# A change to a kernel

A Trainium2 kernel in raw Bass. Each change is traced through the code before it is run; then its result is given, and at the end why.

## The kernel

This version passes the check below. Lines that stand in the diff are not repeated here, as marked.

~~~python
from contextlib import ExitStack
import concourse.bass as bass
from concourse import mybir
F32 = mybir.dt.float32
F16 = mybir.dt.float16
BF16 = mybir.dt.bfloat16
I32 = mybir.dt.int32
U32 = mybir.dt.uint32
ALU = mybir.AluOpType
ACT = mybir.ActivationFunctionType
# ... lines 11 to 33 stand in the diff
    tiles = batch // P
# ... lines 35 to 60 stand in the diff
        def ps(name, shape):
            return ctx.enter_context(nc.psum_tensor(name, shape, F32))
        def sem(name):
# ... lines 64 to 85 stand in the diff
        w1 = sb("w1", [P, len(k1), n_h1])
        w2 = sb("w2", [P, m1, n_h2])
        w3 = sb("w3", [P, m2])
# ... lines 89 to 151 stand in the diff
        @block.gpsimd
# ... lines 153 to 254 stand in the diff
                    else:
# ... lines 256 to 437 stand in the diff
    from concourse import mybir
# ... lines 439 to 453 stand in the diff
~~~

## The check

Each version is built for the chip and then run in the instruction-level simulator with its race detector on. The run must end, and the outputs must be finite and agree with the reference within bounds. A version can fail by a data race, a semaphore race, a deadlock, NaN or inf, wrong values, a read of memory that it has not written, or a refusal by the build. The simulator fills memory that was never written with NaN and refuses most reads of bytes that still belong to an earlier tile.

## Change 1, to the kernel above

~~~diff
--- before.py
+++ after.py
@@ -11,23 +11,31 @@
 P = 128
 DMA = 16
 FEATURES = 27
-GROUP = 4
-LOOKED_UP = [range(0, 9, 3), range(14, 20, 3)]
-GATHERED = [range(1, 13, 3), range(2, 14, 3), range(9, 21, 3), range(13, 25, 3), range(23, 27), range(20, 22)]
-FIRST = ["u0", "u1", "u2", "g0", "u3", "g1", "u4", "g2", "g3", "u5", "u6", "g4"]
-LAST_LOOK_UP = 3
-KEEP_WARM = 10
-ONEHOT_ACT = (2, 3)
+D = 128
+LOOKED = [0, 3, 6, 9, 14, 17, 20, 21, 23]
+GATHERED = [[1, 2, 4, 5], [7, 8, 10, 11], [12, 13, 15, 16], [18, 19, 22], [24, 25, 26]]
+FEATURE_AT = [*LOOKED, *(f for group in GATHERED for f in group)]
+CHUNKS = 8
+VOCAB = P * CHUNKS
+N_LOOK = len(LOOKED)
+N_GATHER = FEATURES - N_LOOK
+GROUPS = len(GATHERED)
+RING = 2
 SIDE = FEATURES - 1
-PER_BANK = 16
-CHUNKS = 8
+SLOTS = 32
+WEIGHTS = SLOTS + SIDE
+QUARTERS = 4
+STEPS = 8
+ORDER = [
+    "T9", "D0.0", "D0.1", "D0.2", "D0.3", "T10", "Z0",
+    "D1.0", "V0", "D1.1", "H0", "D1.2", "I0", "D1.3", "Y0", "T11", "Z1", "T12", "V1", "T13", "H1", "T14", "I1",
+    "D2.0", "Y1", "D2.1", "D2.2", "D2.3", "T15", "Z2", "T16", "V2", "H2", "T17", "I2", "T18", "Y2", "T19",
+    "D3.0", "D3.1", "D3.2", "D3.3", "Z3", "V3", "H3", "I3", "Y3",
+]
 def pair_of(i):
     return i * (i - 1) // 2
-def span(group):
-    return slice(group[0], group[-1] + 1, group.step)
-def build(nc, dense_ctx, ids, tables, W_top1, b_top1, W_top2, b_top2, W_top3, y):
+def build(nc, dense_ctx, ids_rows, ids_look, tbl_look, tables, W_top1, b_top1, W_top2, b_top2, W_top3, y):
     batch, n_dense = dense_ctx.shape
-    d = tables[0].shape[1]
     n_in, n_h1 = W_top1.shape
     n_h2 = W_top2.shape[1]
     pairs = pair_of(FEATURES)
@@ -35,26 +43,11 @@
     k1 = [(k, min(P, n_in - k)) for k in range(0, n_in, P)]
     m1, m2 = n_h1 // P, n_h2 // P
     half1 = m1 // 2
-    zt_cut = len(k1) - 1
-    k_last = k1[-1][1]
-    rounds = P // PER_BANK
-    half_rounds = rounds // 2
-    assert m2 == 2 and d == P and n_in == pairs + n_dense
-    looked_groups = [*LOOKED_UP, GATHERED[-1]]
-    looked = [f for group in looked_groups for f in group]
-    gathered = [f for group in GATHERED for f in group]
-    n_look = len(looked) - len(GATHERED[-1])
-    assert sorted(looked[:n_look] + gathered) == list(range(FEATURES))
-    rows = tables[looked[0]].shape[0]
-    assert all(tables[f].shape[0] == rows for f in looked) and rows % CHUNKS == 0 and rows <= 2048
-    V = rows // CHUNKS
-    V16 = V // 16 * 16
-    dve_banks = (len(GATHERED) + 1) // 2
-    act_banks = len(GATHERED) // 2
-    n_tables = len(looked)
-    last_group = len(GATHERED) - 1
-    group_of = [g for g, group in enumerate(looked_groups) for _ in group]
-    place_of = [n for group in looked_groups for n in range(len(group))]
+    assert n_in == pairs + n_dense and m2 == 2 and m1 == 4 and tiles == 4
+    def turned_by_dve(n):
+        return n > N_LOOK and n % 2 == 0
+    def turned_before(n, dve):
+        return sum(turned_by_dve(x) == dve for x in range(n))
     with ExitStack() as ctx:
         def sb(name, shape, dt=F32):
             return ctx.enter_context(nc.sbuf_tensor(name, shape, dt))
@@ -64,22 +57,20 @@
             return ctx.enter_context(nc.semaphore(name))
         ident = sb("ident", [P, P])
         ident16 = sb("ident16", [P, P], F16)
-        vocab_col = sb("vocab_col", [V, CHUNKS], I32)
-        vocab = sb("vocab", [V, CHUNKS, P], F16)
+        vocab_col = sb("vocab_col", [P, CHUNKS], I32)
+        vocab = sb("vocab", [P, CHUNKS, P], F16)
         ids_all = sb("ids_all", [P, tiles, FEATURES], I32)
-        ids16 = sb("ids16", [P, n_tables, tiles], F16)
-        vocab_bias = sb("vocab_bias", [V, CHUNKS])
-        one = sb("one", [V, 1])
-        distance = sb("distance", [V, CHUNKS, P], F16)
-        ids_row = sb("ids_row", [V, n_tables, batch], F16)
-        onehot = sb("onehot", [V, n_tables, CHUNKS, P], BF16)
-        tbl = sb("tbl", [V, n_tables, CHUNKS, d])
-        rest = sb("rest", [V, n_tables, CHUNKS, d])
-        third = sb("third", [V, n_tables, CHUNKS, d], BF16)
-        X = sb("X", [P, 2, len(gathered), d])
-        ET = sb("ET", [P, P, FEATURES])
-        G = sb("G", [SIDE, SIDE, P])
-        Z = sb("Z", [P, n_in])
+        ids_l = sb("ids_l", [N_LOOK, batch], I32)
+        ids16 = sb("ids16", [N_LOOK, batch], F16)
+        ids_row = sb("ids_row", [P, N_LOOK, batch], F16)
+        tbl = sb("tbl", [P, N_LOOK, CHUNKS, D])
+        rest = sb("rest", [P, RING, CHUNKS, D])
+        third = sb("third", [P, RING, CHUNKS, D], BF16)
+        onehot = sb("onehot", [P, RING, CHUNKS, batch], BF16)
+        X = sb("X", [P, 2, N_GATHER, D])
+        ET = sb("ET", [P, batch, SLOTS])
+        G = sb("G", [SIDE, 2, SIDE, P])
+        Z = sb("Z", [P, 2, n_in])
         ZT = sb("ZT", [P, len(k1), P])
         h1T = sb("h1T", [P, m1, P])
         h2T = sb("h2T", [P, m2, P])
@@ -89,63 +80,46 @@
         b1 = sb("b1", [P, m1])
         b2 = sb("b2", [P, m2])
         y_sb = sb("y_sb", [P, tiles])
-        ps_x = [ps(f"ps_x{i}", [P, GROUP, P]) for i in range(2)]
-        ps_l = [ps(f"ps_l{i}", [P, GROUP, P]) for i in range(2)]
-        ps_g = [ps(f"ps_g{i}", [P, GROUP, P]) for i in range(2)]
-        ps_m = [ps(f"ps_m{i}", [P, GROUP, P]) for i in range(2)]
-        ps_z = ps_m[0][:, :, :].rearrange("p a b -> p (a b)")
-        ps_zt = ps_m
-        ps_h1 = ps_g
-        ps_h2 = ps_m
-        ps_y = ps_g[0]
-        ps_look = [*ps_l, ps_x[last_group % 2]]
-        ps_ids = [*ps_x, *ps_l, *ps_g, ps_m[0]]
+        ps_l = [ps(f"ps_l{i}", [P, batch]) for i in range(2)]
+        ps_x = [ps(f"ps_x{i}", [P, 4, P]) for i in range(2)]
+        ps_g = [ps(f"ps_g{i}", [P, 512]) for i in range(2)]
+        ps_m = [ps(f"ps_m{i}", [P, 4, P]) for i in range(2)]
+        ps_ids = [*ps_g, *ps_l]
         def high(x):
             return x.bitcast(BF16)[:, 1::2]
         ident_zero, ident_ready, ident16_ready = sem("ident_zero"), sem("ident_ready"), sem("ident16_ready")
         numbered, vocab_ready = sem("numbered"), sem("vocab_ready")
-        ids_in, ids16_ready = sem("ids_in"), sem("ids16_ready")
-        bias_ready = sem("bias_ready")
-        ids_spread = sem("ids_spread")
-        row_ready = sem("row_ready")
-        tbl_in = [sem(f"tbl_in{k}") for k in range(n_tables)]
-        rest_ready, third_ready = sem("rest_ready"), sem("third_ready")
-        onehot_ready = [sem(f"onehot_ready{k}") for k in range(n_tables)]
-        distance_ready = sem("distance_ready")
-        looked_up = [sem(f"looked_up{k}") for k in range(n_look)]
-        x_in = [[sem(f"x_in{b}{g}") for g in range(len(GATHERED))] for b in range(2)]
-        dense_in, w1_in, w2_in, small_in = sem("dense_in"), sem("w1_in"), sem("w2_in"), sem("small_in")
-        turned = [sem(f"turned{g}") for g in range(len(GATHERED))]
-        et_x = [sem("et_x_dve"), sem("et_x_act")]
-        et_l = [sem("et_l_dve"), sem("et_l_act")]
-        dots = sem("dots")
-        g_dve, g_act = sem("g_dve"), sem("g_act")
-        z_laid = sem("z_laid")
-        z_kept = sem("z_kept")
-        z_turned = sem("z_turned")
-        zt_dve, zt_act = sem("zt_dve"), sem("zt_act")
-        h1_done = sem("h1_done")
-        h1_dve, h1_act = sem("h1_dve"), sem("h1_act")
-        h2_done = sem("h2_done")
-        h2_dve, h2_act = sem("h2_dve"), sem("h2_act")
+        ids_in, look_in, ids16_ready = sem("ids_in"), sem("look_in"), sem("ids16_ready")
+        ids_spread, row_ready = sem("ids_spread"), sem("row_ready")
+        tbl_in = [sem(f"tbl_in{f}") for f in range(N_LOOK)]
+        rest_ready, third_ready, onehot_ready = sem("rest_ready"), sem("third_ready"), sem("onehot_ready")
+        looked_up, et_l = sem("looked_up"), sem("et_l")
+        edge_ready = sem("edge_ready")
+        x_in = [[sem(f"x_in{b}{g}") for g in range(GROUPS)] for b in range(2)]
+        turned = sem("turned")
+        et_x_dve, et_x_act = sem("et_x_dve"), sem("et_x_act")
+        dense_in, w1_in, w2_in, small_in = [sem("dense_in0"), sem("dense_in1")], sem("w1_in"), sem("w2_in"), sem("small_in")
+        dots, g_dve, g_act = sem("dots"), sem("g_dve"), sem("g_act")
+        z_laid, z_kept, z_turned, zt_kept = sem("z_laid"), sem("z_kept"), sem("z_turned"), sem("zt_kept")
+        h1_done, h1_dve, h1_act = sem("h1_done"), sem("h1_dve"), sem("h1_act")
+        h2_done, h2_dve, h2_act = sem("h2_done"), sem("h2_dve"), sem("h2_act")
         y_done, y_kept, y_out = sem("y_done"), sem("y_kept"), sem("y_out")
         dense_tiles = dense_ctx.rearrange("(p t) c -> t p c", t=tiles)
         block = ctx.enter_context(nc.Block())
         @block.sync
         def _(sp):
-            sp.dma_start(ids_all[:, :, :], ids.rearrange("(p t) f -> p t f", t=tiles)).then_inc(ids_in, DMA)
-            for k, f in enumerate(looked):
-                table = tables[f].rearrange("(v c) d -> v (c d)", c=CHUNKS)
-                to = tbl[:, k, :, :].rearrange("v c d -> v (c d)")
-                sp.dma_start(to[0:V16, :], table[0:V16, :]).then_inc(tbl_in[k], DMA)
-                sp.dma_start(to[V16:V, :], table[V16:V, :]).then_inc(tbl_in[k], DMA)
-            sp.dma_start(Z[:, pairs:n_in], dense_tiles[0, :, :]).then_inc(dense_in, DMA)
+            sp.dma_start(ids_all[:, :, :], ids_rows.rearrange("(p t) f -> p t f", t=tiles)).then_inc(ids_in, DMA)
+            sp.dma_start(ids_l[:, :], ids_look).then_inc(look_in, DMA)
+            for f in range(N_LOOK):
+                sp.dma_start(tbl[:, f, :, :].rearrange("v c d -> v (c d)"), tbl_look[f, :, :]).then_inc(tbl_in[f], DMA)
+            for t in range(2):
+                sp.dma_start(Z[:, t, pairs:n_in], dense_tiles[t, :, :]).then_inc(dense_in[t], DMA)
             for c, (k, kn) in enumerate(k1):
                 sp.dma_start(w1[0:kn, c, :], W_top1[k:k + kn, :]).then_inc(w1_in, DMA)
             sp.dma_start(w2[:, :, :], W_top2.rearrange("(c p) n -> p c n", p=P)).then_inc(w2_in, DMA)
-            with sp.Fori(1, tiles) as t:
-                sp.wait_ge(z_turned, t)
-                sp.dma_start(Z[:, pairs:n_in], dense_tiles[t, :, :]).then_inc(dense_in, DMA)
+            for t in range(2, tiles):
+                sp.wait_ge(z_turned, t - 1)
+                sp.dma_start(Z[:, t % 2, pairs:n_in], dense_tiles[t, :, :]).then_inc(dense_in[t % 2], DMA)
             sp.wait_ge(y_kept, tiles)
             sp.dma_start(y.rearrange("(p t) o -> p (t o)", t=tiles), y_sb[:, :]).then_inc(y_out, DMA)
             sp.wait_ge(y_out, DMA)
@@ -153,102 +127,105 @@
         def _(pool):
             pool.memset(ident[:, :], 0.0).then_inc(ident_zero, 1)
             pool.iota(vocab_col[:, :], pattern=[[1, CHUNKS]], base=0, channel_multiplier=CHUNKS).then_inc(numbered, 1)
-            pool.memset(one[:, :], 1.0).then_inc(numbered, 1)
             pool.wait_ge(ident_zero, 1)
             pool.affine_select(out=ident[:, :], in_=ident[:, :], compare_op=ALU.not_equal, fill=1.0,
                                base=0, pattern=[[-1, P]], channel_multiplier=1).then_inc(ident_ready, 1)
             pool.wait_ge(ids_in, DMA)
             for t in range(tiles):
-                q = 0
-                for g, group in enumerate(GATHERED if t else GATHERED[:-1]):
+                at = 0
+                for g, group in enumerate(GATHERED):
                     if t >= 2:
-                        pool.wait_ge(turned[g], t - 1)
+                        pool.wait_ge(turned, (t - 2) * GROUPS + g + 1)
                     for f in group:
                         pool.indirect_dma_start(
-                            out=X[:, t % 2, q, :], out_offset=None, in_=tables[f][:, :],
+                            out=X[:, t % 2, at, :], out_offset=None, in_=tables[f][:, :],
                             in_offset=bass.IndirectOffsetOnAxis(ap=ids_all[:, t, f:f + 1].bitcast(U32), axis=0),
                         ).then_inc(x_in[t % 2][g], DMA)
-                        q += 1
+                        at += 1
         @block.tensor
         def _(pe):
-            def look_up(k, half, t):
-                g, n = group_of[k], place_of[k]
-                if half == 0:
-                    if n == 0 and t:
-                        pe.wait_ge(et_l[g], t)
-                    if k == n_look:
-                        pe.wait_ge(et_x[last_group % 2], last_group // 2)
+            def spread_ids(f):
+                if f >= len(ps_ids):
+                    pe.wait_ge(row_ready, f - len(ps_ids) + 1)
+                pe.matmul(ps_ids[f % len(ps_ids)][:, 0:batch], ident16[0:N_LOOK, f:f + 1].to_broadcast([N_LOOK, P]),
+                          ids16[:, :], start=True, stop=True).then_inc(ids_spread, 1)
+            def look_up(f):
+                if f >= 2:
+                    pe.wait_ge(et_l, f - 1)
+                pe.wait_ge(third_ready, f + 1)
+                pe.wait_ge(onehot_ready, f + 1)
+                slot = f % RING
+                for c in range(CHUNKS):
+                    parts = (high(tbl[:, f, c, :]), high(rest[:, slot, c, :]), third[:, slot, c, :])
+                    for n, part in enumerate(parts):
+                        last = pe.matmul(ps_l[f % 2][:, :], part, onehot[:, slot, c, :],
+                                         start=(c == 0 and n == 0), stop=(c == CHUNKS - 1 and n == 2))
+                last.then_inc(looked_up, 1)
+            def turn(n):
+                t, g = divmod(n, GROUPS)
+                size = len(GATHERED[g])
+                at = sum(len(x) for x in GATHERED[:g])
+                pe.wait_ge(x_in[t % 2][g], (t // 2 + 1) * DMA * size)
+                if n >= 2:
+                    if turned_by_dve(n - 2):
+                        pe.wait_ge(et_x_dve, turned_before(n - 1, True))
+                    else:
+                        pe.wait_ge(et_x_act, turned_before(n - 1, False))
+                for x in range(size):
+                    last = pe.transpose(ps_x[n % 2][:, x, :], X[:, t % 2, at + x, :], ident[:, :])
+                last.then_inc(turned, 1)
+            def products(t, r):
+                e = t * QUARTERS + r
+                if r == 0:
                     if t == 0:
-                        pe.wait_ge(third_ready, k + 1)
-                    pe.wait_ge(onehot_ready[k], t + 1)
-                for c in range(half * CHUNKS // 2, (half + 1) * CHUNKS // 2):
-                    for part, values in enumerate((high(tbl[:, k, c, :]), high(rest[:, k, c, :]), third[:, k, c, :])):
-                        last = pe.matmul(ps_look[g][:, n, :], values, onehot[:, k, c, :],
-                                         start=(c == 0 and part == 0), stop=(c == CHUNKS - 1 and part == 2))
-                if half and k < n_look:
-                    last.then_inc(looked_up[k], 1)
-                elif half and k == n_tables - 1:
-                    last.then_inc(turned[last_group], 1)
-            def turn(g, t):
-                group = GATHERED[g]
-                q = sum(len(x) for x in GATHERED[:g])
-                loads = t // 2 + 1 if t % 2 or g < last_group else t // 2
-                pe.wait_ge(x_in[t % 2][g], loads * DMA * len(group))
-                before = t * (dve_banks, act_banks)[g % 2] + g // 2
-                if before:
-                    pe.wait_ge(et_x[g % 2], before)
-                for n in range(len(group)):
-                    last = pe.transpose(ps_x[g % 2][:, n, :], X[:, t % 2, q + n, :], ident[:, :])
-                last.then_inc(turned[g], 1)
-            def products(t):
-                todo = [(k, half) for k in range(n_look) for half in range(2)] if t + 1 < tiles else []
-                def look_up_next():
-                    if todo:
-                        look_up(*todo.pop(0), t + 1)
-                def fill_wait():
-                    look_up_next()
-                    if t + 1 == tiles:
-                        for _ in range(KEEP_WARM):
-                            pe.matmul(ps_l[0][:, 0, :], ident16[:, :], ident16[:, :], start=True, stop=True)
-                look_up_next()
-                pe.wait_ge(et_x[0], (t + 1) * dve_banks)
-                pe.wait_ge(et_x[1], (t + 1) * act_banks)
-                pe.wait_ge(et_l[0], t + 1)
-                pe.wait_ge(et_l[1], t + 1)
+                        pe.wait_ge(et_l, N_LOOK)
+                        pe.wait_ge(edge_ready, 1)
+                    pe.wait_ge(et_x_dve, turned_before((t + 1) * GROUPS, True))
+                    pe.wait_ge(et_x_act, turned_before((t + 1) * GROUPS, False))
+                if e >= 2:
+                    pe.wait_ge(g_dve, 2 * (e - 1))
+                    pe.wait_ge(g_act, 2 * (e - 1))
+                for n in range(STEPS):
+                    for h in range(2):
+                        first = t * P + 64 * h + 2 * (r * STEPS + n)
+                        two = ET[:, first:first + 2, :]
+                        last = pe.matmul(ps_g[e % 2][64 * h:64 * h + WEIGHTS, n * 2 * SIDE:(n + 1) * 2 * SIDE],
+                                         two.rearrange("d s f -> d (s f)")[:, 0:WEIGHTS], two[:, :, 1:FEATURES],
+                                         start=True, stop=True)
+                last.then_inc(dots, 1)
+            def lay(t):
+                pe.wait_ge(g_dve, 2 * QUARTERS * (t + 1))
+                pe.wait_ge(g_act, 2 * QUARTERS * (t + 1))
                 if t:
+                    pe.wait_ge(h2_act, t)
+                out = ps_m[0][:, :, :].rearrange("p a b -> p (a b)")
+                for i in range(1, FEATURES):
+                    last = pe.transpose(out[:, pair_of(i):pair_of(i + 1)], G[0:i, t % 2, i - 1, :], ident[0:i, 0:i])
+                last.then_inc(z_laid, 1)
+            def turn_z(t):
+                pe.wait_ge(z_kept, t + 1)
+                pe.wait_ge(dense_in[t % 2], (t // 2 + 1) * DMA)
+                if t:
+                    pe.wait_ge(h2_dve, t)
+                for c, (k, kn) in enumerate(k1):
+                    last = pe.transpose(ps_m[1][0:kn, c, :], Z[:, t % 2, k:k + kn], ident[:, :])
+                last.then_inc(z_turned, 1)
+            def first_layer(t):
+                pe.wait_ge(zt_kept, t + 1)
+                if t == 0:
+                    pe.wait_ge(w1_in, len(k1) * DMA)
+                else:
                     pe.wait_ge(y_kept, t)
-                for r in range(rounds):
-                    if r >= 2:
-                        pe.wait_ge((g_dve, g_act)[r % 2], t * half_rounds + r // 2)
-                    bank = ps_g[r % 2][:, :, :].rearrange("p a b -> p (a b)")
-                    for n in range(PER_BANK):
-                        p = r * PER_BANK + n
-                        last = pe.matmul(bank[0:SIDE, n * SIDE:(n + 1) * SIDE], ET[:, p, 0:SIDE],
-                                         ET[:, p, 1:FEATURES], start=True, stop=True)
-                    last.then_inc(dots, 1)
-                fill_wait()
-                pe.wait_ge(g_dve, (t + 1) * half_rounds)
-                pe.wait_ge(g_act, (t + 1) * half_rounds)
-                for i in range(1, FEATURES):
-                    last = pe.transpose(ps_z[:, pair_of(i):pair_of(i + 1)], G[0:i, i - 1, :], ident[0:i, 0:i])
-                last.then_inc(z_laid, 1)
-                fill_wait()
-                pe.wait_ge(z_kept, t + 1)
-                pe.wait_ge(dense_in, (t + 1) * DMA)
-                for c, (k, kn) in enumerate(k1):
-                    bank, slot = (ps_zt[0], c) if c < zt_cut else (ps_zt[1], 0)
-                    last = pe.transpose(bank[0:kn, slot, :], Z[:, k:k + kn], ident[:, :])
-                last.then_inc(z_turned, 1)
-                fill_wait()
-                pe.wait_ge(zt_dve, t + 1)
-                pe.wait_ge(zt_act, t + 1)
                 for m in range(m1):
                     for c, (k, kn) in enumerate(k1):
-                        last = pe.matmul(ps_h1[1 - m // half1][:, m % half1, :], w1[0:kn, c, m * P:(m + 1) * P],
-                                         ZT[0:kn, c, :], start=(c == 0), stop=(c == len(k1) - 1))
+                        last = pe.matmul(ps_l[m // half1][:, (m % half1) * P:(m % half1 + 1) * P],
+                                         w1[0:kn, c, m * P:(m + 1) * P], ZT[0:kn, c, :],
+                                         start=(c == 0), stop=(c == len(k1) - 1))
                     if m % half1 == half1 - 1:
                         last.then_inc(h1_done, 1)
-                look_up_next()
+            def second_layer(t):
+                if t == 0:
+                    pe.wait_ge(w2_in, DMA)
                 for half in range(2):
                     if half == 0:
                         pe.wait_ge(h1_act, (t + 1) * half1)
@@ -256,182 +233,176 @@
                         pe.wait_ge(h1_dve, (t + 1) * half1)
                     for m in range(m2):
                         for c in range(half * half1, (half + 1) * half1):
-                            last = pe.matmul(ps_h2[1 - m][:, 0, :], w2[:, c, m * P:(m + 1) * P], h1T[:, c, :],
+                            last = pe.matmul(ps_m[m][:, 0, :], w2[:, c, m * P:(m + 1) * P], h1T[:, c, :],
                                              start=(c == 0), stop=(c == m1 - 1))
                         if half:
                             last.then_inc(h2_done, 1)
-                look_up_next()
+            def third_layer(t):
+                if t == 0:
+                    pe.wait_ge(small_in, 3 * DMA)
                 pe.wait_ge(h2_act, t + 1)
                 pe.wait_ge(h2_dve, t + 1)
                 for c in range(m2):
-                    last = pe.matmul(ps_y[:, 0, 0:1], h2T[:, c, :], w3[:, c:c + 1],
-                                     start=(c == 0), stop=(c == m2 - 1))
+                    last = pe.matmul(ps_l[0][:, 0:1], h2T[:, c, :], w3[:, c:c + 1], start=(c == 0), stop=(c == m2 - 1))
                 last.then_inc(y_done, 1)
-                look_up_next()
-                return todo
             pe.wait_ge(ident16_ready, 1)
-            pe.wait_ge(ids16_ready, len(looked_groups))
-            for k in range(n_tables):
-                for t in range(tiles):
-                    last = pe.matmul(ps_ids[k][0:V, t, :], ids16[:, k, t:t + 1].to_broadcast([P, V]), ident16[:, :],
-                                     start=True, stop=True)
-                last.then_inc(ids_spread, 1)
-            pe.wait_ge(row_ready, n_tables)
+            pe.wait_ge(ids16_ready, 1)
+            for f in range(N_LOOK):
+                spread_ids(f)
+            pe.wait_ge(row_ready, N_LOOK)
             pe.wait_ge(ident_ready, 1)
-            for step in FIRST:
-                if step[0] == "u":
-                    look_up(int(step[1:]), 0, 0)
-                    look_up(int(step[1:]), 1, 0)
+            for f in range(N_LOOK):
+                look_up(f)
+                turn(f)
+            for step in ORDER:
+                stage, t, r = step[0], int(step[1:].split(".")[0]), int(step.split(".")[-1]) if "." in step else 0
+                if stage == "T":
+                    turn(t)
+                elif stage == "D":
+                    products(t, r)
+                elif stage == "Z":
+                    lay(t)
+                elif stage == "V":
+                    turn_z(t)
+                elif stage == "H":
+                    first_layer(t)
+                elif stage == "I":
+                    second_layer(t)
                 else:
-                    turn(int(step[1:]), 0)
-            pe.wait_ge(w1_in, len(k1) * DMA)
-            pe.wait_ge(w2_in, DMA)
-            pe.wait_ge(small_in, 3 * DMA)
-            left = products(0)
-            for t in range(1, tiles):
-                for g in range(len(GATHERED)):
-                    turn(g, t)
-                    share = -(-len(left) // (LAST_LOOK_UP - g + 1)) if 1 <= g <= LAST_LOOK_UP else 0
-                    for _ in range(share):
-                        look_up(*left.pop(0), t)
-                left = products(t)
-        def et_part(group, bank):
-            return ET[:, :, span(group)].rearrange("d p f -> d f p"), bank[:, 0:len(group), :]
-        def g_round(r):
-            to = G[:, :, r * PER_BANK:(r + 1) * PER_BANK].rearrange("j i p -> j p i")
-            bank = ps_g[r % 2][:, :, :].rearrange("p a b -> p (a b)")
-            return to, bank[0:SIDE, 0:PER_BANK * SIDE].rearrange("j (p i) -> j p i", i=SIDE)
+                    third_layer(t)
+        def et_part(n):
+            t, g = divmod(n, GROUPS)
+            size = len(GATHERED[g])
+            at = N_LOOK + sum(len(x) for x in GATHERED[:g])
+            to = ET[:, t * P:(t + 1) * P, at:at + size].rearrange("d p f -> d f p")
+            return to, ps_x[n % 2][:, 0:size, :]
+        def g_part(t, r, q):
+            to = G[:, t % 2, :, 32 * q + r * STEPS:32 * q + (r + 1) * STEPS].rearrange("j i p -> j p i")
+            bank = ps_g[(t * QUARTERS + r) % 2][32 * q:32 * q + SIDE, 0:STEPS * 2 * SIDE]
+            bank = bank.rearrange("j (p s i) -> j p s i", s=2, i=SIDE)
+            return to, bank[:, :, q % 2, :]
         @block.vector
         def _(dve):
-            def make_onehot(k, t):
-                shape = [V, CHUNKS, P]
-                mine = ids_row[:, k, bass.ds(t * P, P)].unsqueeze(1).to_broadcast(shape)
-                dve.tensor_tensor(onehot[:, k, :, :], mine, vocab[:, :, :], ALU.is_equal).then_inc(onehot_ready[k], 1)
-            def cut(k):
-                def flat(x):
-                    return x[:, k, :, :].rearrange("v c d -> v (c d)")
-                dve.wait_ge(tbl_in[k], 2 * DMA)
-                dve.tensor_tensor(flat(rest), flat(tbl), high(flat(tbl)), ALU.subtract).then_inc(rest_ready, 1)
-                dve.wait_ge(rest_ready, k + 1)
-                dve.tensor_tensor(flat(third), flat(rest), high(flat(rest)), ALU.subtract).then_inc(third_ready, 1)
-            def keep_looked_up(t):
-                dve.wait_ge(looked_up[len(LOOKED_UP[0]) - 1], t + 1)
-                dve.tensor_copy(*et_part(LOOKED_UP[0], ps_l[0])).then_inc(et_l[0], 1)
-            def keep_gathered(g, t):
-                dve.wait_ge(turned[g], t + 1)
-                dve.tensor_copy(*et_part(GATHERED[g], ps_x[0])).then_inc(et_x[0], 1)
-            def make_next_first(t):
-                dve.wait_ge(looked_up[0], t + 1)
-                make_onehot(0, t + 1)
-            def products(t, more):
-                for r in range(0, rounds, 2):
-                    dve.wait_ge(dots, t * rounds + (r + 1))
-                    dve.tensor_copy(*g_round(r)).then_inc(g_dve, 1)
-                    if more:
-                        for k in range(1 + (n_look - 1) * (r // 2) // half_rounds,
-                                       1 + (n_look - 1) * (r // 2 + 1) // half_rounds):
-                            dve.wait_ge(looked_up[k], t + 1)
-                            make_onehot(k, t + 1)
+            def cut(f):
+                def flat(x, at):
+                    return x[:, at, :, :].rearrange("v c d -> v (c d)")
+                slot = f % RING
+                dve.wait_ge(tbl_in[f], DMA)
+                if f >= RING:
+                    dve.wait_ge(looked_up, f - RING + 1)
+                dve.tensor_tensor(flat(rest, slot), flat(tbl, f), high(flat(tbl, f)), ALU.subtract).then_inc(rest_ready, 1)
+                dve.wait_ge(rest_ready, f + 1)
+                dve.tensor_tensor(flat(third, slot), flat(rest, slot), high(flat(rest, slot)), ALU.subtract) \
+                   .then_inc(third_ready, 1)
+            def make_onehot(f):
+                dve.wait_ge(row_ready, f + 1)
+                shape = [P, CHUNKS, tiles, P]
+                mine = ids_row[:, f, :].rearrange("v (t p) -> v t p", p=P).unsqueeze(1).to_broadcast(shape)
+                to = onehot[:, f % RING, :, :].rearrange("v c (t p) -> v c t p", p=P)
+                dve.tensor_tensor(to, mine, vocab[:, :, :].unsqueeze(2).to_broadcast(shape), ALU.is_equal) \
+                   .then_inc(onehot_ready, 1)
+            def keep_turned(n):
+                dve.wait_ge(turned, n + 1)
+                dve.tensor_copy(*et_part(n)).then_inc(et_x_dve, 1)
+            def keep_products(t, r):
+                dve.wait_ge(dots, t * QUARTERS + r + 1)
+                if r == 0 and t >= 2:
+                    dve.wait_ge(z_laid, t - 1)
+                for q in range(2):
+                    dve.tensor_copy(*g_part(t, r, q)).then_inc(g_dve, 1)
+            def keep_z(t):
                 dve.wait_ge(z_laid, t + 1)
-                dve.tensor_copy(Z[:, 0:pairs], ps_z[:, 0:pairs]).then_inc(z_kept, 1)
-                dve.wait_ge(z_turned, t + 1)
-                dve.tensor_copy(ZT[:, 0:zt_cut, :], ps_zt[0][:, 0:zt_cut, :]).then_inc(zt_dve, 1)
+                if t >= 2:
+                    dve.wait_ge(z_turned, t - 1)
+                dve.tensor_copy(Z[:, t % 2, 0:pairs], ps_m[0][:, :, :].rearrange("p a b -> p (a b)")[:, 0:pairs]) \
+                   .then_inc(z_kept, 1)
+            def keep_h1(t):
                 dve.wait_ge(h1_done, t * 2 + 2)
                 for m in range(half1, m1):
-                    dve.tensor_scalar(h1T[:, m, :], ps_h1[0][:, m - half1, :], b1[:, m:m + 1], 0.0, ALU.add, ALU.max) \
-                       .then_inc(h1_dve, 1)
+                    dve.tensor_scalar(h1T[:, m, :], ps_l[1][:, (m - half1) * P:(m - half1 + 1) * P], b1[:, m:m + 1], 0.0,
+                                      ALU.add, ALU.max).then_inc(h1_dve, 1)
+            def keep_h2(t):
                 dve.wait_ge(h2_done, t * m2 + 2)
-                dve.tensor_scalar(h2T[:, 1, :], ps_h2[0][:, 0, :], b2[:, 1:2], 0.0, ALU.add, ALU.max) \
-                   .then_inc(h2_dve, 1)
-                if more:
-                    keep_looked_up(t + 1)
+                dve.tensor_scalar(h2T[:, 1, :], ps_m[1][:, 0, :], b2[:, 1:2], 0.0, ALU.add, ALU.max).then_inc(h2_dve, 1)
+            def keep_y(t):
                 dve.wait_ge(y_done, t + 1)
-                dve.tensor_copy(y_sb[:, bass.ds(t, 1)], ps_y[:, 0, 0:1]).then_inc(y_kept, 1)
-            dve.wait_ge(ids_in, DMA)
-            k = 0
-            for group in looked_groups:
-                dve.tensor_copy(ids16[:, k:k + len(group), :],
-                                ids_all[:, :, span(group)].rearrange("p t f -> p f t")).then_inc(ids16_ready, 1)
-                k += len(group)
+                dve.tensor_copy(y_sb[:, t:t + 1], ps_l[0][:, 0:1]).then_inc(y_kept, 1)
+            dve.memset(ET[:, 0:batch:2, FEATURES:SLOTS], 0.0).then_inc(edge_ready, 1)
             dve.wait_ge(ident_ready, 1)
             dve.tensor_copy(ident16[:, :], ident[:, :]).then_inc(ident16_ready, 1)
+            dve.wait_ge(look_in, DMA)
+            dve.tensor_copy(ids16[:, :], ids_l[:, :]).then_inc(ids16_ready, 1)
             dve.wait_ge(vocab_ready, 1)
-            for k in range(n_tables):
-                cut(k)
-                if k not in ONEHOT_ACT:
-                    dve.wait_ge(row_ready, k + 1)
-                    make_onehot(k, 0)
-            make_next_first(0)
+            for f in range(N_LOOK):
+                cut(f)
+                make_onehot(f)
             dve.wait_ge(small_in, 3 * DMA)
-            products(0, True)
-            with dve.Fori(1, tiles - 1) as t:
-                keep_gathered(0, t)
-                make_next_first(t)
-                for g in range(2, len(GATHERED), 2):
-                    keep_gathered(g, t)
-                products(t, True)
-            for g in range(0, len(GATHERED), 2):
-                keep_gathered(g, tiles - 1)
-            products(tiles - 1, False)
+            for step in ORDER:
+                stage, t, r = step[0], int(step[1:].split(".")[0]), int(step.split(".")[-1]) if "." in step else 0
+                if stage == "T":
+                    if turned_by_dve(t):
+                        keep_turned(t)
+                elif stage == "D":
+                    keep_products(t, r)
+                elif stage == "Z":
+                    keep_z(t)
+                elif stage == "H":
+                    keep_h1(t)
+                elif stage == "I":
+                    keep_h2(t)
+                elif stage == "Y":
+                    keep_y(t)
         @block.scalar
         def _(act):
-            def keep_looked_up(g, t):
-                act.wait_ge(looked_up[len(LOOKED_UP[0]) - 1 if g == 0 else n_look - 1], t + 1)
-                act.copy(*et_part(LOOKED_UP[g], ps_l[g])).then_inc(et_l[g], 1)
-            def keep_gathered(g, t):
-                act.wait_ge(turned[g], t + 1)
-                act.copy(*et_part(GATHERED[g], ps_x[g % 2])).then_inc(et_x[g % 2], 1)
-            def products(t):
-                for r in range(1, rounds, 2):
-                    act.wait_ge(dots, t * rounds + (r + 1))
-                    act.copy(*g_round(r)).then_inc(g_act, 1)
+            def keep_looked_up(f):
+                act.wait_ge(looked_up, f + 1)
+                act.copy(ET[:, :, f], ps_l[f % 2][:, :]).then_inc(et_l, 1)
+            def keep_turned(n):
+                act.wait_ge(turned, n + 1)
+                act.copy(*et_part(n)).then_inc(et_x_act, 1)
+            def keep_products(t, r):
+                act.wait_ge(dots, t * QUARTERS + r + 1)
+                if r == 0 and t >= 2:
+                    act.wait_ge(z_laid, t - 1)
+                for q in range(2, 4):
+                    act.copy(*g_part(t, r, q)).then_inc(g_act, 1)
+            def keep_zt(t):
                 act.wait_ge(z_turned, t + 1)
-                act.copy(ZT[0:k_last, zt_cut, :], ps_zt[1][0:k_last, 0, :]).then_inc(zt_act, 1)
+                act.copy(ZT[:, :, :], ps_m[1][:, 0:len(k1), :]).then_inc(zt_kept, 1)
+            def keep_h1(t):
                 act.wait_ge(h1_done, t * 2 + 1)
                 for m in range(half1):
-                    act.activation(h1T[:, m, :], ps_h1[1][:, m, :], ACT.Relu, bias=b1[:, m:m + 1]).then_inc(h1_act, 1)
+                    act.activation(h1T[:, m, :], ps_l[0][:, m * P:(m + 1) * P], ACT.Relu, bias=b1[:, m:m + 1]) \
+                       .then_inc(h1_act, 1)
+            def keep_h2(t):
                 act.wait_ge(h2_done, t * m2 + 1)
-                act.activation(h2T[:, 0, :], ps_h2[1][:, 0, :], ACT.Relu, bias=b2[:, 0:1]).then_inc(h2_act, 1)
-            act.wait_ge(numbered, 1)
-            act.copy(vocab_bias[:, :], vocab_col[:, :]).then_inc(bias_ready, 1)
-            act.copy(vocab[:, :, :], vocab_col[:, :].unsqueeze(2).to_broadcast([V, CHUNKS, P])).then_inc(vocab_ready, 1)
-            for k in range(n_tables):
-                act.wait_ge(ids_spread, k + 1)
-                act.copy(ids_row[:, k, :].rearrange("v (t p) -> v t p", p=P), ps_ids[k][0:V, :, :]) \
-                   .then_inc(row_ready, 1)
+                act.activation(h2T[:, 0, :], ps_m[0][:, 0, :], ACT.Relu, bias=b2[:, 0:1]).then_inc(h2_act, 1)
             with nc.allow_non_contiguous_dma(reason="biases and W_top3, one value per partition"):
                 act.dma_start(b1[:, :], b_top1.rearrange("(m p) -> p m", p=P)).then_inc(small_in, DMA)
                 act.dma_start(b2[:, :], b_top2.rearrange("(m p) -> p m", p=P)).then_inc(small_in, DMA)
                 act.dma_start(w3[:, :], W_top3.rearrange("(m p) o -> p (m o)", p=P)).then_inc(small_in, DMA)
-            act.wait_ge(bias_ready, 1)
-            act.wait_ge(numbered, 2)
-            for n, k in enumerate(ONEHOT_ACT):
-                if n == 0:
-                    act.wait_ge(row_ready, k + 1)
-                else:
-                    act.wait_ge(onehot_ready[ONEHOT_ACT[n - 1]], 1)
-                for c in range(CHUNKS):
-                    act.activation(distance[:, c, :], ids_row[:, k, 0:P], ACT.Abs, bias=vocab_bias[:, c:c + 1],
-                                   scale=-1.0).then_inc(distance_ready, 1)
-                act.wait_ge(distance_ready, (n + 1) * CHUNKS)
-                act.activation(onehot[:, k, :, :], distance[:, :, :], ACT.Relu, bias=one[:, :], scale=-1.0) \
-                   .then_inc(onehot_ready[k], 1)
-            for step in FIRST:
-                n = int(step[1:])
-                if step[0] == "g":
-                    keep_gathered(n, 0)
-                elif n == n_tables - 1:
-                    keep_gathered(last_group, 0)
-                elif n < n_look and place_of[n] == len(LOOKED_UP[group_of[n]]) - 1:
-                    keep_looked_up(group_of[n], 0)
+            act.wait_ge(numbered, 1)
+            act.copy(vocab[:, :, :], vocab_col[:, :].unsqueeze(2).to_broadcast([P, CHUNKS, P])).then_inc(vocab_ready, 1)
+            for f in range(N_LOOK):
+                act.wait_ge(ids_spread, f + 1)
+                act.copy(ids_row[:, f, :], ps_ids[f % len(ps_ids)][:, 0:batch]).then_inc(row_ready, 1)
+            for f in range(N_LOOK):
+                keep_looked_up(f)
+                keep_turned(f)
             act.wait_ge(small_in, 3 * DMA)
-            products(0)
-            with act.Fori(1, tiles) as t:
-                for g in range(1, len(GATHERED), 2):
-                    keep_gathered(g, t)
-                    if g == LAST_LOOK_UP:
-                        keep_looked_up(1, t)
-                products(t)
+            for step in ORDER:
+                stage, t, r = step[0], int(step[1:].split(".")[0]), int(step.split(".")[-1]) if "." in step else 0
+                if stage == "T":
+                    if not turned_by_dve(t):
+                        keep_turned(t)
+                elif stage == "D":
+                    keep_products(t, r)
+                elif stage == "V":
+                    keep_zt(t)
+                elif stage == "H":
+                    keep_h1(t)
+                elif stage == "I":
+                    keep_h2(t)
 def kernel(**inputs):
     import numpy as np
     import concourse.bacc as bacc
@@ -439,15 +410,35 @@
     from concourse.bass_utils import run_bass_kernel_spmd
     nc = bacc.Bacc("TRN2", target_bir_lowering=False, num_devices=1)
     arrays, aps = {}, {}
-    for name, value in inputs.items():
+    def give(name, value):
         value = np.ascontiguousarray(value)
         arrays[f"in_{name}"] = value
         aps[name] = nc.dram_tensor(f"in_{name}", value.shape, mybir.dt.from_np(value.dtype),
                                    kind="ExternalInput").ap()
-    batch = inputs["ids"].shape[0]
+        return aps[name]
+    ids = np.asarray(inputs["ids"])
+    batch = ids.shape[0]
+    tiles = batch // P
+    order = [32 * (2 * (p // 64) + p % 2) + p % 64 // 2 for p in range(P)]
+    placed = ids.reshape(P, tiles, FEATURES)[order]
+    row_of = []
+    for i in range(FEATURES):
+        for j in range(i):
+            a, b = FEATURE_AT[i], FEATURE_AT[j]
+            row_of.append(pair_of(max(a, b)) + min(a, b))
+    W1 = np.asarray(inputs["W_top1"])
+    row_of.extend(range(len(row_of), W1.shape[0]))
+    looked = np.zeros((N_LOOK, VOCAB, D), np.float32)
+    for n, f in enumerate(LOOKED):
+        table = np.asarray(inputs[f"tbl_{f}"])
+        assert table.shape[0] <= VOCAB
+        looked[n, :table.shape[0]] = table
+    tables = {f: give(f"tbl_{f}", inputs[f"tbl_{f}"]) for group in GATHERED for f in group}
     y = nc.dram_tensor("out_y", (batch, 1), mybir.dt.float32, kind="ExternalOutput").ap()
-    tables = [aps[f"tbl_{f}"] for f in range(FEATURES)]
-    build(nc, aps["dense_ctx"], aps["ids"], tables, aps["W_top1"], aps["b_top1"], aps["W_top2"], aps["b_top2"],
-          aps["W_top3"], y)
+    build(nc, give("dense_ctx", inputs["dense_ctx"]), give("ids", placed.reshape(batch, FEATURES)),
+          give("ids_look", placed[:, :, LOOKED].transpose(2, 1, 0).reshape(N_LOOK, batch)),
+          give("tbl_look", looked.reshape(N_LOOK, P, CHUNKS * D)), tables,
+          give("W_top1", W1[row_of]), give("b_top1", inputs["b_top1"]), give("W_top2", inputs["W_top2"]),
+          give("b_top2", inputs["b_top2"]), give("W_top3", inputs["W_top3"]), y)
     result = run_bass_kernel_spmd(nc, [arrays], core_ids=[0])
     return result.results[0]["out_y"]
~~~

### Trace

1. Hunks in order.
- Constants: nine looked-up tables, five gathered groups, a ring of 2, ET slots of 32, and an `ORDER` list.
- Buffers: `ids_l`, a ringed `rest`/`third`/`onehot`, `ET [P,batch,32]`, doubled `G` and `Z`.
- PSUM: `ps_l`, `ps_x`, `ps_g`, `ps_m`, two banks each, with `ps_ids` over `ps_g` and `ps_l`.
- Semaphores: single `looked_up`, `turned`, `et_l`; split `et_x_*`, `dense_in[2]`; new `edge_ready`, `zt_kept`, `look_in`.
- SP, Pool, PE, DVE and ACT streams are rewritten over `ORDER`.
- Host: ids permuted, W1 rows permuted, tables padded to 1024 rows.

2. Space. The asserts give batch 512, n_h1 512 and n_h2 256. Bytes per partition: ident 512, ident16 256, vocab_col 32, vocab 2048, ids_all 432, ids_l 2048, ids16 1024, ids_row 9216: 15568. tbl 36864, rest 8192, third 4096, onehot 16384: 81104. X 18432, ET 65536, G 26624: 191696. h1T 2048, h2T 1024, w2 4096, small tiles 48: 198912. Z, ZT and w1 depend on n_dense. With three chunks (n_in at most 384) they take at most 3072+1536+6144=10752, total 209664. The Trainium skill gives about 208 KiB usable, 212992. It fits by about 3,200 bytes. With four chunks and n_in=415 the total is 212472, still inside. n_dense itself is not printed.

3. Does the permutation agree with the product layout? For q, `g_part` stores bank rows 32q..32q+25, sample s=q%2, at position p=32q+8r+n. That sample sits in ET column 64(q//2)+2(8r+n)+q%2. Host `order` at that column returns 32(2h+s)+(column%64)//2, which is p. The dense rows and y use plain p. `ids_look` is flattened as t*P+p, matching `ET[:, t*P+...]`. Agreed.

4. Features: 9+18=27, all distinct. Z column `pair_of(i)+j` meets W1 row `pair_of(max)+min` of the original features. Table row 8v+c agrees with the iota's `channel_multiplier=CHUNKS`. fp16 holds ids below 1024 exactly.

5. Does the 58-column weight slice read unwritten ET slots? It takes slots 0..31 of the even sample and 0..25 of the odd one. Even slots 27..31 are zeroed by `dve.memset(ET[:, 0:batch:2, FEATURES:SLOTS], 0.0)`, and `pe.wait_ge(edge_ready, 1)` precedes the first product. The moving side reads 1..26, all kept. Output rows 64h..64h+57 cover both 26-row reads. Closed.

6. Id spreading: f=4 reuses `ps_g[0]` after row_ready 1; f=8 waits for 5. PE then waits for 9, so the banks are free for look-ups and products. Closed.

7. Ring: `cut(2)` waits for looked_up 1, so slot 0 of rest, third and onehot is free. `cut(8)` waits for 7, meaning look_up(6). look_up(2) waits for et_l 1 before bank 0; look_up(8) waits for 7. No cycle: DVE f needs PE f-2, and PE f needs ACT f-2.

8. Gathered turns: n=0..9, 11, 13.. go to ACT and 10, 12..18 to DVE. turn(12) waits for et_x_dve 1, which is copy 10; turn(19) waits for et_x_act `turned_before(18, False)`=14, covering 17. Pool at t=2, g=0 waits for turned 1, and at t=3, g=4 for turned 10. Each `x_in` wait is for a full total, and the next DMAs start only after it has been met. Closed.

9. Products: e=4 waits for 6 on both counters, covering e=2 (2 copies per engine each). e=15 waits for 28. G's half t%2 is rewritten at t=2 after z_laid 1 and at t=3 after 2. DVE reads quadrants 0,1 and ACT quadrants 2,3 of one bank together. The Trainium skill on PSUM states that different quadrants of one bank run clean; a simulator that judged by whole bank would object, but no line shows that.

10. `ps_m[0]`: lay(t) waits for h2_act t; keep_z is finished before turn_z through z_kept. `ps_m[1]`: turn_z waits for h2_dve t; keep_zt finishes before first_layer through zt_kept. `ps_l`: products(0) waits for et_l 9, later first layers for y_kept t, and Y0, Y1, Y2 precede H1, H2, H3. ZT is rewritten at V1, after H0; h2T at I1, after Y0. Dense: t=2 waits for z_turned 1, t=3 for 2. All four streams follow `ORDER`, and every wait points to an earlier step or to the current step's producer. No deadlock.

11. New read shape in keep_zt: `act.copy(ZT[:, :, :], ps_m[1][:, 0:len(k1), :])`. Who writes all of it? The writer is `pe.transpose(ps_m[1][0:kn, c, :], Z[:, t % 2, k:k + kn], ident[:, :])`. Chunks before the last have kn=128. The last has n_in minus a multiple of 128, where n_in=351+n_dense. With n_dense=13, as an illustration, kn=108 and partitions 108..127 of slot 2 get nothing.

12. Could an earlier user of that bank have filled them? `ps_ids = [*ps_g, *ps_l]` leaves ps_m out. Look-ups use ps_l, turns ps_x, products ps_g. `lay` uses ps_m[0], and second_layer writes only slot 0 of ps_m[1], later. At t=0 the last slot's partitions kn..127 have therefore never been written. The removed code read only `ps_zt[1][0:k_last, 0, :]`; the new one reads every partition.

13. Does it reach the result? first_layer reads `ZT[0:kn, c, :]`, so the stray rows stay out of y. The read still happens, and the copy takes the NaN fill into ZT. The exception is kn=128, meaning n_dense=33 modulo 128. The size is not printed, but the old separate `k_last` copy suggests a partial last chunk.

14. Host and operands: the one-hot compare has three free dims with zero-step broadcasts. The transposes keep fp32. `assert table.shape[0] <= VOCAB` for tables 9 and 23 rests on sizes not printed. Nothing there points to a failure.

15. Weighing: orders, counts, layout and space close. The one fault is the full-partition read of ps_m[1] in the first keep_zt, met on every schedule whenever the last chunk is partial. The forecast is a read of never-written PSUM. What remains open is a last chunk of exactly 128 or a simulator that lets the unused NaN pass.

Verdict before the run: it reads memory that it has not written, or goes out of bounds (chance of passing: 42 in 100).

### Result

The version read memory that it had not written, or went out of bounds.

~~~text
RuntimeError: Attempt to read data for psum tensor ps_m1 (id: 8) accessed memory that's partially uninitialized
~~~

## Trying a fix

Steps 11 and 12 found this: `ps_m1` in the message is `ps_m[1]`, partially uninitialized where `keep_zt` copies 128 partitions of a partial last chunk. The repair tried here reads only kn partitions of that slot, and `first_layer` counts both resulting copies.

~~~diff
--- before.py
+++ after.py
@@ -212,5 +212,5 @@
                 last.then_inc(z_turned, 1)
             def first_layer(t):
-                pe.wait_ge(zt_kept, t + 1)
+                pe.wait_ge(zt_kept, 2 * (t + 1))
                 if t == 0:
                     pe.wait_ge(w1_in, len(k1) * DMA)
@@ -369,5 +369,7 @@
             def keep_zt(t):
                 act.wait_ge(z_turned, t + 1)
-                act.copy(ZT[:, :, :], ps_m[1][:, 0:len(k1), :]).then_inc(zt_kept, 1)
+                full, kn = len(k1) - 1, k1[-1][1]
+                act.copy(ZT[:, 0:full, :], ps_m[1][:, 0:full, :]).then_inc(zt_kept, 1)
+                act.copy(ZT[0:kn, full, :], ps_m[1][0:kn, full, :]).then_inc(zt_kept, 1)
             def keep_h1(t):
                 act.wait_ge(h1_done, t * 2 + 1)
~~~

Each copy now reads exactly what the transposes in `turn_z` wrote, and `first_layer` reads no other rows of `ZT`. Two increments per tile meet the doubled wait, the only wait on `zt_kept`. No buffer grows. With 351 pair columns there are at least two full chunks. The stop came at the first `keep_zt`, so the layers and the later tiles remain untested; their counts and bank reuse close on paper, which makes a pass likely. Chance of passing: 86 in 100.

The patched version passed the check.

The passing run confirms the narrowed read of `ps_m[1]` and the doubled wait on `zt_kept` together; neither hunk ran alone, and the patched version was not run on a chip. The later tiles and the three layers now also pass. The patch cures the fault and gives up the single merged copy in `keep_zt`. Filling the whole last slot in `turn_z` would be another place to mend.

## Why change 1 failed

The rule that decides the case comes from the message: every byte that a copy like this one reads must have been written, even if its value is never used. Before the change the removed copy of `ps_zt[1][0:k_last, 0, :]` kept the read within the rows that the transpose had filled.

On a chip the old form would copy stale PSUM into `ZT` rows that `first_layer` skips through `ZT[0:kn, c, :]`. The code thus keeps them out of `y`, and only the checker objects (not run on a chip).

The trace in hindsight. Steps 11 and 12 decided it. Step 13 is false in "the copy takes the NaN fill into ZT": the message shows the read itself refused, so nothing was copied. Steps 1 and 10 are also false in one point that does not touch the verdict: only the PE, DVE and ACT streams loop over `ORDER`, while the SP and Pool streams have loops of their own. The 108 in step 11 rested on an assumed n_dense of 13, marked as an illustration. The result settles step 15's two doubts: the last chunk was partial, and the checker does not let this unused unwritten read pass. The patched version keeps the split of one `ps_g` bank between DVE and ACT by quadrants, and the table assert of step 14, so neither fails this check.

To carry over. When a read is widened, as where separate copies are merged into one full-tile read, compare its range with what its writers have filled by then, the partial last chunk above all. Rows that no later instruction uses still count as read.
